# A change to a kernel

A Trainium2 kernel in raw Bass. Each change is traced through the code before it is run; then its result is given, and at the end why.

## The inputs

From the reference program:

~~~python
kernel_name = 'mk_gnn_preln_d2_gnn_r8_b9e438'
~~~

The reference program's inputs, by name, type and shape:

~~~text
x: float32 [6250, 128]
src: int32 [200000]
dst: int32 [200000]
edge_attr_64: float32 [200000, 64]
L0_gnn_W: float32 [128, 128]
L0_gnn_att: float32 [1, 4, 64]
L0_gnn_bias: float32 [128]
L1_gnn_W1: float32 [320, 256]
L1_gnn_b1: float32 [256]
L1_gnn_W2: float32 [256, 128]
L1_gnn_b2: float32 [128]
~~~

## The kernel

This version passes the check below. Parts that the changes do not touch are left out, as marked.

~~~python
from contextlib import ExitStack
import concourse.bass as bass
from concourse import mybir
F32 = mybir.dt.float32
BF16 = mybir.dt.bfloat16
I32 = mybir.dt.int32
F16 = mybir.dt.float16
ALU = mybir.AluOpType
ACT = mybir.ActivationFunctionType
X = mybir.AxisListType.X
P = 128
NODES, EDGES = 6250, 200000
D, HEADS, OC, ED, HID = 128, 4, 32, 64, 256
NB = -(-NODES // P)
NODES_P = NB * P
G = 8
GE = G * P
NG = -(-EDGES // GE)
EDGES_P = NG * GE
BLK = P // 2
NBK = NODES_P // BLK
NGS = -(-((EDGES + NBK * (P - 1)) // P) // (2 * G)) * 2
TILES = NGS * G
USED = (EDGES + NBK * (P - 1)) // P
TAIL_U = -(-(USED - (NGS - 1) * G) // 2)
SLOTS = TILES * P
LAST = (EDGES - (NG - 1) * GE) // G
EPS = 1e-5
SLOPE = 0.2
F_SD, F_LOW, F_DLOW, F_DHIGH, F_IDX, REC = ED, ED + 4, ED + 5, ED + 6, ED + 7, ED + 8
# ... lines 31 to 36 stand in the diff
R_FINE, R_DST, R_END, ROWS = NB + 8, NB + 24, 2 * NB + 24, 6
BIG, FAR = 3.0e38, -1.0e30
assert TILES % (2 * FILL) == 0 and NG == 4 * NB and R_END <= P and NGS % 2 == 0 and TILES % 4 == 0 and EDGES == (NG - 1) * GE + LAST * G
def pairs(eng, body, n):
# ... lines 41 to 55 left out
def first(k, n=1):
    return isinstance(k, int) and k < n
# ... lines 58 to 60 left out
class Chain:
    def __init__(self, eng, sem):
        self.eng, self.sem, self.n = eng, sem, 0
    def __call__(self, ins):
        self.n += 1
        ins.then_inc(self.sem, 1)
        self.eng.wait_ge(self.sem, self.n)
def row(ap, *dims):
    return ap.unsqueeze(1).to_broadcast(list(dims))
def col(ap, *dims):
    return ap.unsqueeze(len(dims) - 1).to_broadcast(list(dims))
def build(nc, x, src, dst, src_t, dst_t, ea, W, att, bias, W1, b1, W2, b2, out):
# ... lines 73 to 83 left out
    with ExitStack() as top:
# ... lines 85 to 90 left out
        iota = sb("iota", [P, P], F32)
        part = sb("part", [P, 1], F32)
        ident = sb("ident", [P, P], F32)
        ones = sb("ones", [P, P], F32)
# ... lines 95 to 98 left out
        wgt = sb("wgt", [P, HEADS, NB], F32)
# ... lines 100 to 105 left out
        with ExitStack() as edges:
# ... lines 107 to 114 left out
            high_two = sb("high_two", [P, NG, G, 2], BF16, edges)
# ... lines 116 to 134 left out
            s_ld = [sem(f"group_loaded{k}") for k in range(2)]
# ... lines 136 to 144 left out
            PRE = G * NB
# ... lines 146 to 169 left out
            with ExitStack() as ctx:
                FOUR, HB = 4, NB + 1
# ... lines 172 to 192 left out
                oh_low = sb("oh_low", [P, 2, FOUR, P, G], BF16, ctx)
                oh_high = sb("oh_high", [P, 2, FOUR, G, HB], BF16, ctx)
# ... lines 195 to 197 left out
                s_sb, s_fb, s_db = sem("source_digits"), sem("flat_source_digits"), sem("destination_digits")
# ... lines 199 to 230 left out
                def _(pool):
                    pool.iota(iota_i[:, :], [[1, P]], base=0, channel_multiplier=0).then_inc(s_iota, 1)
                    pool.iota(part_i[:, :], [[0, 1]], base=0, channel_multiplier=1).then_inc(s_iota, 1)
                    pool.memset(ones[:, :], 1.0).then_inc(s_iota, 1)
# ... lines 235 to 238 left out
                    pool.iota(pad[:, :, F_IDX].bitcast(I32), [[ROW_STEP, FILL]], base=0, channel_multiplier=1).then_inc(s_pad, 1)
                @block.vector
                def _(v):
# ... lines 242 to 274 left out
                    v.tensor_scalar(src_p, src_p, 7, None, ALU.arith_shift_right).then_inc(s_sb, 1)
                    v.wait_ge(s_sb, 1)
                    v.tensor_copy(low_src[:, :, :].rearrange("p g j -> p (g j)"), bits[0]).then_inc(s_dig, 1)
                    def onehots(it, par):
                        if not first(it, 2):
                            v.wait_ge(s_hist, it - 1)
                        of = low_src[:, bass.ds(it * FOUR, FOUR), :]
                        v.tensor_tensor(oh_low[:, par, :, :, :], of.unsqueeze(2).to_broadcast([P, FOUR, P, G]),
                                        iota_g[:, :, :].unsqueeze(1).to_broadcast([P, FOUR, P, G]), ALU.is_equal)
                        of = high_two[:, bass.ds(it * FOUR, FOUR), :, :].rearrange("p k j s -> p (k j) s")
                        v.tensor_tensor(oh_high[:, par, :, :, :].rearrange("p k j (a s) -> p (k j) a s", s=2),
                                        of.unsqueeze(2).to_broadcast([P, FOUR * G, HB // 2, 2]),
                                        iota_b[:, 0:HB].rearrange("p (a s) -> p a s", s=2).unsqueeze(1)
                                        .to_broadcast([P, FOUR * G, HB // 2, 2]), ALU.is_equal).then_inc(s_oh1, 1)
# ... lines 289 to 293 left out
                    v.tensor_scalar(bits[1], s_of, 7, None, ALU.arith_shift_right)
                    v.tensor_scalar(bits[2], s_of, 4, 7, ALU.arith_shift_right, ALU.bitwise_and)
                    v.tensor_scalar(bits[3], s_of, 15, None, ALU.bitwise_and).then_inc(s_fb, 1)
                    v.wait_ge(s_attl, 32)
                    for s in range(2):
                        v.tensor_tensor(wa[:, s, :, :], wx[:, 0:D].rearrange("p (h c) -> p h c", h=HEADS),
                                        attb[:, :, s, :], ALU.mult)
                    link(v.memset(head[:, :, :], 0.0))
                    v.tensor_reduce(wx[:, D:D + 2 * HEADS], wa[:, :, :, :].rearrange("p s h c -> p (s h) c"),
# ... lines 303 to 310 stand in the diff
                    v.tensor_scalar(bits[3], d_of, P - 1, None, ALU.bitwise_and).then_inc(s_fb, 1)
                    v.memset(eps_col[:, :], EPS).then_inc(s_eps, 1)
                    v.wait_ge(s_in, 16)
                    for b in range(NB):
                        v.bn_stats(bn[:, b, :], xs[:, b, :]).then_inc(s_bn, 1)
                    v.wait_ge(s_bn, NB)
                    v.tensor_tensor(pair[:, :, :], bn[:, :, 1:3], bn[:, :, 4:6], ALU.add)
                    link(v.tensor_tensor(st[:, 0, :], bn[:, :, 1], bn[:, :, 4], ALU.subtract))
                    link(v.scalar_tensor_tensor(out=st[:, 1, :], in0=st[:, 0, :], scalar=0.25, in1=st[:, 0, :], op0=ALU.mult, op1=ALU.mult))
                    v.scalar_tensor_tensor(out=st[:, 3, :], in0=pair[:, :, 1], scalar=1.0 / D, in1=st[:, 1, :],
                                           op0=ALU.mult, op1=ALU.add).then_inc(s_var, 1)
# ... lines 322 to 329 left out
                    v.wait_ge(s_ld[0], 96)
# ... lines 331 to 352 left out
                def _(pe):
                    def count(it, par):
                        pe.wait_ge(s_oh1, it + 1)
                        for k in range(FOUR):
                            for j in range(G):
                                mm = pe.matmul(cnt[:, PRE:PRE + NB], oh_low[:, par, k, :, j], oh_high[:, par, k, j, 0:NB],
                                               start=first(it) and k == 0 and j == 0,
                                               stop=isinstance(it, int) and it == NB - 1 and k == FOUR - 1 and j == G - 1,
                                               skip_group_check=True)
                        mm.then_inc(s_hist, 1)
                    def step(it, par, last=False):
# ... lines 364 to 388 left out
                def _(act):
# ... lines 390 to 395 left out
                    def digit_rows(k):
                        act.wait_ge(s_fb, k + 1)
                        for r in range(3):
                            ins = act.activation(rows[:, 3 * k + r, :], bits[1 + r], ACT.Copy)
# ... lines 400 to 448 left out
            with ExitStack() as ctx:
                NBANK, DEEP = G // 2, 4
# ... lines 451 to 535 left out
                def _(v):
# ... lines 537 to 603 left out
                    v.tensor_tensor(xb[:, :, :], xb[:, :, :], row(bias_b[:, :], P, NB, D), ALU.add).then_inc(s_xb, 1)
                @block.tensor
                def _(pe):
                    def matched(g, par, k):
# ... lines 608 to 611 left out
                        for j in range(HG):
                            of = hx[0:R_DST, par, (k * HG + j) * P:(k * HG + j + 1) * P]
                            mm = pe.matmul(rk[k][:, j * P:(j + 1) * P], of, of, start=False, stop=True, skip_group_check=True)
                        mm.then_inc(s_rk, 1)
                    def looked(g, par, b):
                        if not first(g):
                            pe.wait_ge(s_red, (g - 1) * NBANK + (b + 1))
                        for k in range(2):
                            j = 2 * b + k
                            slots = slice(j * P, (j + 1) * P)
                            to = lk[b][:, k * LK:(k + 1) * LK]
                            pe.matmul(to, hx[0:R_END, par, slots], mask[0:R_END, :], start=True, stop=False, skip_group_check=True)
                            of = tab[:, par, j - 1, :] if j else tab[:, 1 - par, G - 1, :]
                            pe.matmul(to[:, 0:NB], low[:, par, 0, slots], of, start=False, stop=True, skip_group_check=True)
                            mm = pe.matmul(to[:, NB:LK], low[:, par, 1, slots], tab_sd[:, :, :].rearrange("p h a -> p (h a)"),
                                           start=False, stop=True, skip_group_check=True)
                        mm.then_inc(s_lk, 1)
# ... lines 629 to 632 left out
                    def group(g, par, last=False):
# ... lines 634 to 644 left out
                        if first(g):
# ... lines 646 to 648 left out
                    group(NG - 1, 1, last=True)
        S = TILES
        pw = sb("pw", [P, NBK, HID], F32)
        agg = sb("agg", [P, NB, HID], F32)
# ... lines 653 to 659 stand in the diff
            with ExitStack() as ctx:
                CH = 4
                SC = S // CH
                FW = F_IDX - F_SD
                fld = agg_flat[:, 0:S * FW].rearrange("p (s f) -> p s f", f=FW)
                line = [agg_flat[:, h * S:(h + 1) * S] for h in range(HEADS + 1)]
                hd = sb("hd", [P, S, HF], F32, ctx)
                low_out = sb("low_out", [P, S], I32, ctx)
                lowrow = sb("lowrow", [P, S], BF16, ctx)
# ... lines 669 to 680 left out
                part4 = S // 4
# ... lines 682 to 684 left out
                s_hd, s_ch, s_e0 = sem("heads_loaded"), sem("softmax_chain"), sem("carry_zeroed")
                s_endr, s_endt, s_carr, s_cart = sem("ends_ready"), sem("ends_turned"), sem("carry_ready"), sem("carry_turned")
                s_mr, s_exp = sem("max_taken"), sem("exp_ready")
                s_dn, s_ln, s_fin = sem("sums_spread"), sem("log_ready"), sem("log_weight_ready")
# ... lines 689 to 694 stand in the diff
                    for k in range(CH):
                        sp.dma_start(fld[:, k * SC:(k + 1) * SC, :], recs[:, k * SC:(k + 1) * SC, F_SD:F_IDX]).then_inc(s_in[k], 16)
                    sp.wait_ge(s_lr, 1)
                    sp.dma_start(low_row_d.rearrange("(p c) -> p c", p=P), lowrow[:, :]).then_inc(s_ls, 16)
                    sp.wait_ge(s_ls, 16)
                @block.gpsimd
                def _(pool):
                    pool.iota(low_in[:, :], [[1, TILES]], base=0, channel_multiplier=0).then_inc(s_pi, 1)
                    for a in range(NB):
                        pool.indirect_dma_start(head_d, bass.IndirectOffsetOnAxis(ap=head_i[:, a:a + 1], axis=0),
                                                head[:, a, :], None).then_inc(s_heads, 16)
                @block.tensor
                def _(pe):
                    def turned(k, both):
                        pe.wait_ge(s_endr, k + 1)
                        mm = pe.transpose(tps[0][0:HEADS, 0:P], ends[:, 0, :], ident[:, :])
                        if both:
                            mm = pe.transpose(tps[1][0:HEADS, 0:P], ends[:, 1, :], ident[:, :])
                        mm.then_inc(s_endt, 1)
                    def back(k, both):
                        pe.wait_ge(s_carr, k + 1)
                        mm = pe.transpose(tps[2][:, 0:HEADS], carT[:, 0, 0:P], ident[0:HEADS, 0:HEADS])
                        if both:
                            mm = pe.transpose(tps[2][:, HEADS:2 * HEADS], carT[:, 1, 1:P + 1], ident[0:HEADS, 0:HEADS])
                        mm.then_inc(s_cart, 1)
                    pe.wait_ge(s_ge, 1)
                    for k in range(4):
                        mm = pe.matmul(bp[k][0:HALF_ROW + 1, 0:part4], ones[0:NBK, 0:HALF_ROW + 1],
                                       rest[0:NBK, k * part4:(k + 1) * part4], start=True, stop=True)
                    mm.then_inc(s_bp, 1)
# ... lines 725 to 729 left out
                def _(act):
                    act.wait_ge(s_heads, 16 * NB)
                    act.dma_start(hd[:, :, :], head_d[0:SLOTS, :].rearrange("(p c) f -> p c f", p=P)).then_inc(s_hd, 16)
                    for k in range(CH):
# ... lines 734 to 740 stand in the diff
                        act.activation(sc[:, h, :], sc[:, h, :], ACT.Exp, scale=-1.0).then_inc(s_exp, 1)
                    act.wait_ge(s_mr, HEADS + 1)
                    act.activation(fall[:, :, :], peak[:, 1, :, :], ACT.Exp).then_inc(s_exp, 1)
                    for h in range(HEADS):
                        act.wait_ge(s_dn, h + 1)
# ... lines 746 to 754 stand in the diff
                    v.memset(tiny[:, :], 1e-30)
                    v.memset(fwd[:, S:S + 1], 0.0)
                    v.memset(flagT[:, :, :], 0.0)
                    v.memset(carT[:, :, :], 0.0).then_inc(s_e0, 1)
                    v.wait_ge(s_e0, 1)
                    v.wait_ge(s_pi, 1)
                    v.tensor_scalar(rest[:, :], low_in[:, :], last[:, 0:1], None, ALU.is_ge).then_inc(s_ge, 1)
                    v.wait_ge(s_bp, 1)
                    link(v.memset(blk[:, :], 0))
                    for row_at, to in ((0, 0), (HALF_ROW, 1)):
                        for k in range(4):
                            ins = v.tensor_scalar(blk[row_at:row_at + 1, to + k * part4:to + (k + 1) * part4],
# ... lines 767 to 775 left out
                    v.tensor_copy(ends[:, 1, :], fwd[:, 0:1].to_broadcast([P, HEADS])).then_inc(s_endr, 1)
                    for h in range(HEADS):
                        ins = v.tensor_tensor_scan(al[:, h, :], fwd[:, 0:S], hd[:, :, h], 0.0, ALU.mult, ALU.add)
# ... lines 779 to 783 left out
                    v.tensor_copy(ends[:, 0, :], al[:, :, S - 1]).then_inc(s_endr, 1)
# ... lines 785 to 787 left out
                    def exchange(k, op, both):
                        v.wait_ge(s_endt, k + 2)
                        for s in range(1 + both):
                            ins = v.tensor_copy(endsT[:, s, :], tps[s][0:HEADS, 0:P])
                        link(ins)
                        ins = v.tensor_tensor_scan(carT[:, 0, 1:P + 1], flagT[:, 0, 0:P], endsT[:, 0, :], 0.0, ALU.mult, op)
                        if both:
                            link(v.tensor_tensor_scan(carT[:, 1, 0:P][:, ::-1], flagT[:, 2, 0:P][:, ::-1], endsT[:, 1, ::-1], 0.0,
                                                      ALU.mult, op))
                            ins = v.tensor_tensor(carT[:, 1, 0:P], carT[:, 1, 0:P], flagT[:, 1, 0:P], ALU.mult)
                        ins.then_inc(s_carr, 1)
# ... lines 799 to 819 left out
                    for h in range(HEADS):
                        ins = v.scalar_tensor_tensor(out=al[:, h, :], in0=from_first[:, :], scalar=car[:, 0, h:h + 1], in1=al[:, h, :],
                                                     op0=ALU.mult, op1=ALU.add)
                    link(ins)
                    for k in range(CH):
                        v.wait_ge(s_in[k], 16)
                        at = slice(k * SC, (k + 1) * SC)
                        for h in range(HEADS):
                            ins = v.tensor_tensor(al[:, h, at], al[:, h, at], fld[:, at, h], ALU.add)
# ... lines 829 to 831 left out
                        for h in range(HEADS):
                            ins = v.tensor_tensor_scan(hd[:, at, h], no_head[:, at], al[:, h, at],
                                                       hd[:, k * SC - 1:k * SC, h] if k else 0.0, ALU.mult, ALU.max)
                        link(ins)
                    def spread(h):
                        return v.tensor_tensor_scan(sc[:, h, ::-1], next_no_head[:, ::-1], hd[:, ::-1, h], 0.0, ALU.mult, ALU.max)
                    for h in range(HEADS):
                        ins = spread(h)
# ... lines 840 to 844 left out
                    v.wait_ge(s_ld, CH)
                    for h in range(HEADS):
                        v.tensor_tensor(al[:, h, :], al[:, h, :], sc[:, h, :], ALU.subtract).then_inc(s_mr, 1)
# ... lines 848 to 852 left out
                    v.tensor_tensor(peak[:, 1, :, :], peak[:, 0, :, :], peak[:, 1, :, :], ALU.subtract).then_inc(s_mr, 1)
                    for h in range(HEADS):
                        v.wait_ge(s_exp, h + 1)
                        link(v.tensor_tensor(sc[:, h, :], sc[:, h, :], rest[:, :], ALU.mult))
                        link(v.tensor_tensor(sc[:, h, :], sc[:, h, :], line[h], ALU.add))
                        ins = v.tensor_tensor_scan(hd[:, :, h], no_head, sc[:, h, :], 0.0, ALU.mult, ALU.add)
                    link(ins)
                    for h in range(HEADS):
                        spread(h).then_inc(s_dn, 1)
                    v.wait_ge(s_dn, HEADS)
                    v.tensor_copy(piece[:, 0, 0, :], hd[:, S - 1, 0:HEADS])
                    link(v.tensor_copy(piece[:, 0, 1, :], sc[:, :, 0]))
                    v.wait_ge(s_exp, HEADS + 1)
                    link(v.tensor_tensor(piece[:, 1, :, :], piece[:, 0, :, :], fall[:, :, :], ALU.mult))
                    v.tensor_copy(ends[:, :, :], piece[:, 1, :, :]).then_inc(s_endr, 1)
                    exchange(2, ALU.add, True)
                    carried(2, True)
                    whole(piece[:, 1, :, :], piece[:, 1, :, :], ALU.add)
                    v.engine_nop().then_inc(s_dn, 1)
                    v.wait_ge(s_ln, HEADS + 1)
# ... lines 873 to 884 stand in the diff
        with ExitStack() as ctx:
            PG = G // 2
            SIZES = (2, 3, 6, 10, 14, 14)
# ... lines 888 to 892 left out
            chunk = [slice(b, e) for b, e in zip(starts, ENDS)]
            ea_in = sb("g_ea", [P, 2, G, ED], F32, ctx)
            aux = sb("g_aux", [P, 2, G, REC - F_LOW], F32, ctx)
            lrow = sb("g_lrow", [P, 2, GE], BF16, ctx)
# ... lines 897 to 902 left out
            tp = [pb(f"g_tp{k}", ctx) for k in range(2)]
            hp = [pb(f"g_hp{k}", ctx) for k in range(4)]
            ap = [pb(f"g_ap{k}", ctx) for k in range(2)]
# ... lines 906 to 914 stand in the diff
            hid_flat = hid[:, :, :, :].rearrange("p u k f -> p (u k f)")
            w1 = carve(qg_flat, 0, 2 * HID).rearrange("p (s f) -> p s f", s=2)
            pqrow = carve(qg_flat, 2 * HID, RING * 2 * HID).rearrange("p (s f) -> p s f", s=RING)
            hb = carve(qg_flat, (2 + 2 * RING) * HID, 2 * D).rearrange("p (s d) -> p s d", s=2)
            hT = carve(qg_flat, (3 + 2 * RING) * HID, 2 * P).rearrange("p (s d) -> p s d", s=2)
            b1_b = carve(hid_flat, 0, HID)
            bn = carve(hid_flat, HID, NB * 6).rearrange("p (b f) -> p b f", f=6)
            mv = carve(hid_flat, HID + NB * 6, NB * 2).rearrange("p (b f) -> p b f", f=2)
            st = carve(hid_flat, HID + NB * 8, 3 * NB).rearrange("p (k b) -> p k b", k=3)
            eps_col, warm = carve(hid_flat, HID + NB * 11, 1), carve(hid_flat, HID + NB * 11 + 1, 1)
            d_hi, d_w, d_acc = sem("e_high_ready"), sem("e_weights_ready"), sem("e_multiplied")
            d_dist, d_lo = sem("e_distances_ready"), sem("e_low_ready")
            s_x, s_hh, s_par = sem("x_loaded"), sem("h_loaded"), sem("l1_weights_loaded")
            s_pw, s_wg, s_nc = sem("w1c_loaded"), sem("sums_moved"), sem("l1_norm_chain")
# ... lines 929 to 938 left out
            s_const, s_dist, s_neg = sem("g_constants"), sem("g_distances_ready"), sem("g_minus_ready")
# ... lines 940 to 942 left out
            def _(sp):
                def load(g, par):
# ... lines 945 to 948 left out
                    sp.dma_start(ea_in[:, par, :, :], recs[:, :, 0:ED]).then_inc(s_ld[par], 16)
                    if not first(g, 2):
                        sp.wait_ge(s_dist, (g - 1) * 2)
                    sp.dma_start(lrow[ED:P, par, :], low_row_d.rearrange("(g e) -> g e", e=GE)[one, :]
                                 .to_broadcast([BLK, GE])).then_inc(s_lr[par], 16)
# ... lines 954 to 961 left out
                sp.dma_start(b1_b[:, :], b1.rearrange("(o f) -> o f", o=1).to_broadcast([P, HID])).then_inc(s_par, 16)
                sp.dma_start(w1[:, :, :], W1[0:2 * D, :].rearrange("(s d) f -> d s f", s=2)).then_inc(s_par, 16)
                sp.dma_start(w2[:, :, :], W2.rearrange("(s p) d -> p s d", p=P)).then_inc(s_w2, 16)
                sp.dma_start(b2_b[:, :], b2.rearrange("(o f) -> o f", o=1).to_broadcast([P, D])).then_inc(s_w2, 16)
                load(0, 0)
                load(1, 1)
                for i in range(PAIRS):
                    lo, hi = 2 * i, min(2 * i + 2, NB)
                    at, n = lo % RING, hi - lo
                    sp.wait_ge(s_qm, hi)
                    sp.dma_start(q_d[lo * P:hi * P, :].rearrange("(b p) f -> p b f", p=P), pqrow[:, at:at + n, HID:2 * HID]
                                 ).then_inc(s_qs[i % (RING // 2)], 16)
                    sp.wait_ge(s_pm, hi)
# ... lines 975 to 986 left out
            def _(pool):
                for k in range(RING // 2):
                    pool.wait_ge(s_qs[k], 48 * pairs_in(k))
                def gather(g, par):
                    pool.wait_ge(s_ix[par], (g - par) * 8 + 16)
                    pool.sem_inc(s_go2, 1)
                    for j in range(G if not isinstance(g, int) or g < NGS - 1 else 2 * TAIL_U):
                        if j % 2 == 0 and not first(g, 2):
                            pool.wait_ge(s_hid, (g - 2) * PG + (j // 2 + 1))
                            pool.sem_inc(s_go2, 1)
                        pool.indirect_dma_start(qg[:, par, j, :], None, q_d,
                                                bass.IndirectOffsetOnAxis(ap=aux[:, par, j, F_IDX - F_LOW:REC - F_LOW].bitcast(I32), axis=0)
                                                ).then_inc(s_q[par][j // 2], 16)
# ... lines 1000 to 1019 stand in the diff
                v.wait_ge(s_x, 16)
# ... lines 1021 to 1028 stand in the diff
                    link(v.tensor_tensor(by_head, by_head, wgt[:, :, bs].rearrange("p h b -> p b h").unsqueeze(3)
                                         .to_broadcast([P, n, HEADS, OC]), ALU.mult))
                    v.tensor_tensor(x2[:, bs, :], x2[:, bs, :], hh[:, bs, :], ALU.add).then_inc(s_xa, 1)
                    v.wait_ge(s_xa, c + 1)
# ... lines 1033 to 1053 left out
                def p_row(b):
# ... lines 1055 to 1057 left out
                    v.tensor_tensor(pqrow[:, b % RING, 0:HID], hp[b % 4][:, 0:HID], b1_b[:, :], ALU.add).then_inc(s_pm, 1)
# ... lines 1059 to 1070 left out
                def onehot(g, par, half):
                    for j in range(half * HG, (half + 1) * HG):
                        ins = v.tensor_scalar(oh[:, par, j, :], iota[:, :], aux[:, par, j, 0:1], None, ALU.is_equal)
                    ins.then_inc(s_oh, 1)
                def add(g, par, u):
# ... lines 1076 to 1080 left out
                    v.tensor_tensor(qg[:, par, 2 * u:2 * u + 2, :], hp[u][:, :].rearrange("p (k f) -> p k f", k=2),
                                    qg[:, par, 2 * u:2 * u + 2, :], ALU.add).then_inc(s_pre, 1)
# ... lines 1083 to 1087 left out
                def collect(g, j, b):
# ... lines 1089 to 1091 left out
                    to = agg[:, bass.ds(b, 1), :].rearrange("p o f -> p (o f)")
                    v.tensor_tensor(to, to, ap[j // 2 % 2][:, j % 2 * HID:(j % 2 + 1) * HID], ALU.add).then_inc(s_agg, 1)
# ... lines 1094 to 1109 left out
                v.memset(one_col[:, :], 1.0).then_inc(s_const, 1)
# ... lines 1111 to 1119 left out
                with v.Fori(1, NGS // 2 - 1) as i:
                    group(i * 2, 0)
                    group(i * 2 + 1, 1)
                group(NGS - 2, 0)
                group(NGS - 1, 1, last=True)
                for j, b in enumerate(node_blocks(NGS * G - 5) + node_blocks(NGS * G - 1, 1), 3):
                    collect(NGS - 1, j, b)
            @block.scalar
            def _(act):
# ... lines 1129 to 1144 stand in the diff
                    act.activation(st[:, 0, chunk[c]], mv[:, chunk[c], 1], ACT.Sqrt, bias=eps_col[:, 0:1]).then_inc(s_std, 1)
                def normed(b):
                    if b in starts:
                        act.wait_ge(s_rstd, starts.index(b) + 1)
                    if b >= 2:
                        act.wait_ge(s_t, b - 1)
                    act.activation(hb[:, b % 2, :], x2[:, b, :], ACT.Relu, bias=st[:, 2, b:b + 1], scale=st[:, 1, b:b + 1]).then_inc(s_h, 1)
                def q_row(b):
# ... lines 1153 to 1155 left out
                    act.activation(pqrow[:, b % RING, HID:2 * HID], hp[b % 4][:, HID:2 * HID], ACT.Copy).then_inc(s_qm, 1)
# ... lines 1157 to 1159 left out
                for b in range(NB):
# ... lines 1161 to 1163 left out
                    act.activation(hT[:, b % 2, :], tp[b % 2][:, 0:P], ACT.Copy).then_inc(s_hT, 1)
# ... lines 1165 to 1173 left out
                def turned(g, par, k):
# ... lines 1175 to 1177 left out
                    act.activation(mix[0:ED, par, k:G:2, :], tp[par][k * ED:(k + 1) * ED, :].rearrange("p (j e) -> p j e", j=PG),
                                   ACT.Copy).then_inc(s_eaT, 1)
                def distance(g, par, half):
# ... lines 1181 to 1183 left out
                    act.activation(mix[ED:P, par, half * HG:(half + 1) * HG, :].rearrange("p j q -> p (j q)"),
                                   lrow[ED:P, par, cols], ACT.Abs, bias=minus[ED:P, 0, 0:1]).then_inc(s_dist, 1)
                def turned_onehot(g, par, half):
                    act.wait_ge(s_dist, g * 2 + (half + 1))
                    at = mix[ED:P, par, half * HG:(half + 1) * HG, :].rearrange("p j q -> p (j q)")
                    act.activation(at, at, ACT.Relu, bias=one_col[ED:P, 0:1], scale=-1.0).then_inc(s_ohT, 1)
                def group(g, par, last=False):
                    for u in range(PG):
                        if not first(g):
                            act.wait_ge(s_ap, (g - 1) * PG + (u + 1))
                        act.wait_ge(s_pre, g * PG + (u + 1))
                        act.activation(hid[:, u, :, :], qg[:, par, 2 * u:2 * u + 2, :], ACT.Relu).then_inc(s_hid, 1)
                        if not last:
                            if 1 <= u < 3:
                                turned_onehot(g + 1, 1 - par, u - 1)
                            if u < 2:
# ... lines 1200 to 1206 stand in the diff
                turned(0, 0, 0)
                turned(0, 0, 1)
                act.wait_ge(s_xs, 16 * NC)
                act.activation(agg[:, NB // 2:NB, :].rearrange("p b (s d) -> p (b s) d", d=P),
                               row(ones[:, :], P, 2 * (NB - NB // 2), P), ACT.Copy, scale=0.0).then_inc(s_az, 1)
                group(0, 0)
                group(1, 1)
                with act.Fori(1, NGS // 2 - 1) as i:
                    group(i * 2, 0)
                    group(i * 2 + 1, 1)
                group(NGS - 2, 0)
                group(NGS - 1, 1, last=True)
            @block.tensor
# ... lines 1220 to 1232 stand in the diff
                def turn_block(b):
                    if b >= 2:
                        pe.wait_ge(s_hT, b - 1)
                    pe.wait_ge(s_h, b + 1)
# ... lines 1237 to 1247 left out
                def turn(g, par):
                    pe.wait_ge(s_ld[par], (g - par) * 8 + 16)
# ... lines 1250 to 1252 left out
                    for u in range(PG):
                        mm = pe.transpose(tp[par][:, u * P:(u + 1) * P], ea_in[:, par, 2 * u:2 * u + 2, :].rearrange("p j f -> p (j f)"),
                                          ident[:, :])
                    mm.then_inc(s_tp, 1)
# ... lines 1257 to 1261 left out
                def hidden(g, par, u, b):
# ... lines 1263 to 1268 left out
                    for k in range(2):
                        mm = pe.matmul(hp[u][:, k * HID:(k + 1) * HID], mix[:, par, 2 * u + k, :],
                                       pw[:, bass.ds(b[k], 1), :].rearrange("p o f -> p (o f)"), start=True, stop=True)
                    mm.then_inc(s_hp, 1)
                def summed(g, par, u, begin=False):
# ... lines 1274 to 1278 left out
                    for k in range(2):
                        mm = pe.matmul(ap[u % 2][:, k * HID:(k + 1) * HID], oh[:, par, 2 * u + k, :], hid[:, u, k, :],
                                       start=True, stop=True)
                    mm.then_inc(s_ap, 1)
                def group(g, par, last=False):
                    for u in range(PG):
                        if u % 2 == 0:
                            four = blocks_of(g, u)
                        if u == PG - 1:
                            summed(g, par, 0, begin=first(g))
                        elif not first(g):
                            summed(g - 1, 1 - par, u + 1, begin=first(g - 1))
                        hidden(g, par, u, four[2 * (u % 2):2 * (u % 2) + 2])
# ... lines 1292 to 1298 stand in the diff
                pe.wait_ge(s_pw, 16)
                group(0, 0)
                group(1, 1)
                with pe.Fori(1, NGS // 2 - 1) as i:
                    group(i * 2, 0)
                    group(i * 2 + 1, 1)
                group(NGS - 2, 0)
                group(NGS - 1, 1, last=True)
                for u in range(1, PG):
                    summed(NGS - 1, 1, u)
        with ExitStack() as ctx:
            DEEP = 2
# ... lines 1311 to 1314 left out
            parts, stores = (0, 4, 12, 24, 36, NB), (0, 18, 32, 41, 46, NODES // P)
            s_in = [sem(f"o_rows_loaded{k}") for k in range(len(parts) - 1)]
# ... lines 1317 to 1321 left out
            def _(sp):
                rows_of = lambda a, lo, hi: a[lo * P:hi * P, :].rearrange("(b p) d -> p b d", p=P)
                for k in range(len(parts) - 1):
                    sp.dma_start(x2[:, parts[k]:parts[k + 1], :], rows_of(x2_d, parts[k], parts[k + 1])).then_inc(s_in[k], 16)
# ... lines 1326 to 1332 left out
            def _(v):
                def biased(b):
                    if b in parts:
                        v.wait_ge(s_in[parts.index(b)], 16)
                    v.scalar_tensor_tensor(out=x2[:, b, :], in0=b2_b[:, :], scalar=deg[:, b:b + 1], in1=x2[:, b, :],
                                           op0=ALU.mult, op1=ALU.add).then_inc(s_b2, 1)
                v.wait_ge(s_w2, 32)
                biased(0)
                for b in range(NB):
# ... lines 1342 to 1345 left out
                    v.tensor_tensor(x2[:, b, :], x2[:, b, :], op[b % 4][:, 0:D], ALU.add).then_inc(s_x, 1)
# ... lines 1347 to 1355 left out
            def _(pe):
                def turn(b):
# ... lines 1358 to 1360 left out
                    for s in range(2):
                        mm = pe.transpose(tp[b % DEEP][:, s * P:(s + 1) * P], agg[:, b, s * P:(s + 1) * P], ident[:, :])
                    mm.then_inc(s_t, 1)
                turn(0)
                pe.wait_ge(s_w2, 32)
                for b in range(NB):
# ... lines 1367 to 1371 left out
                    for s in range(2):
                        mm = pe.matmul(op[b % 4][:, 0:D], aT[:, b % DEEP, s, :], w2[:, s, :], start=(s == 0), stop=(s == 1))
                    mm.then_inc(s_op, 1)
def kernel(x, src, dst, edge_attr_64, L0_gnn_W, L0_gnn_att, L0_gnn_bias, L1_gnn_W1, L1_gnn_b1, L1_gnn_W2, L1_gnn_b2):
# ... lines 1376 to 1385 left out
    src_p, dst_p = padded(src, EDGES_P, NODES_P), padded(dst, EDGES_P, NODES_P)
# ... lines 1387 to 1398 left out
~~~

## The check

Each version is built for the chip and then run in the instruction-level simulator with its race detector on. The run must end, and the outputs must be finite and agree with the reference within bounds. A version can fail by a data race, a semaphore race, a deadlock, NaN or inf, wrong values, a read of memory that it has not written, or a refusal by the build. The simulator fills memory that was never written with NaN and refuses most reads of bytes that still belong to an earlier tile.

## Change 1, to the kernel above

~~~diff
--- before.py
+++ after.py
@@ -31,6 +31,7 @@
 FILL = 26
 ROW_STEP = (NODES_P - P) // FILL
 HF = HEADS + 1
+QTR, NQ, THREE = 32, NODES_P // 32, 3
 HALF_ROW = 32
 HG = G // 2
 LK = HF * NB
@@ -303,8 +304,8 @@
                                     X, ALU.add).then_inc(s_wx, 1)
                     v.wait_ge(s_dstl, 16)
                     v.wait_ge(s_row, 1)
-                    v.tensor_scalar(bits[0], dst_p, P - 1, None, ALU.bitwise_and)
-                    v.tensor_scalar(src_p, dst_p, 7, None, ALU.arith_shift_right).then_inc(s_db, 1)
+                    v.tensor_scalar(bits[0], dst_p, QTR - 1, None, ALU.bitwise_and)
+                    v.tensor_scalar(src_p, dst_p, 5, None, ALU.arith_shift_right).then_inc(s_db, 1)
                     v.wait_ge(s_flatd, 16)
                     v.tensor_scalar(bits[1], d_of, 7, None, ALU.arith_shift_right)
                     v.tensor_scalar(bits[2], s_of, P - 1, None, ALU.bitwise_and)
@@ -653,7 +654,11 @@
         pw_flat = pw[:, :, :].rearrange("p b f -> p (b f)")
         agg_flat = agg[:, :, :].rearrange("p b f -> p (b f)")
         al, sc = (pw_flat[:, k * HEADS * S:(k + 1) * HEADS * S].rearrange("p (h s) -> p h s", h=HEADS) for k in range(2))
-        low_dst, high_dst, from_first, to_last, rest, low_in = (pw_flat[:, k * S:(k + 1) * S] for k in range(2 * HEADS, 2 * HEADS + 6))
+        rest, low_in, low_half, high_dst, from_first, to_last = (pw_flat[:, k * S:(k + 1) * S] for k in range(2 * HEADS, 2 * HEADS + 6))
+        halved_bf = low_half.bitcast(BF16)
+        low_dst = halved_bf[:, 0:S]
+        high_two = halved_bf[:, S:2 * S].rearrange("p (g j s) -> p g j s", j=HG, s=2)
+        thirds = pw_flat[:, HEADS * S:(2 * HEADS + 2) * S].bitcast(BF16).rearrange("p (k h s) -> p k h s", k=THREE, h=HEADS)
         fwd = pw_flat[:, (2 * HEADS + 6) * S:(2 * HEADS + 7) * S + 1]
         low_in = low_in.bitcast(I32)
         with ExitStack() as soft:
@@ -689,6 +694,8 @@
                 s_lr, s_ls, s_ld = sem("lowrow_ready"), sem("lowrow_stored"), sem("dst_digits_ready")
                 block = ctx.enter_context(nc.Block())
                 recs = rec_d.rearrange("(p c) f -> p c f", p=P)
+                ORDER = [("log", 0), ("log", 1)] + [s for h in range(2, HEADS) for s in (("rest", h - 2), ("log", h))] + [
+                    ("rest", HEADS - 2), ("rest", HEADS - 1)]
                 LOW, DLOW, DHIGH = F_LOW - F_SD, F_DLOW - F_SD, F_DHIGH - F_SD
                 @block.sync
                 def _(sp):
@@ -734,7 +741,11 @@
                         act.wait_ge(s_in[k], 16)
                         at = slice(k * SC, (k + 1) * SC)
                         act.activation(low_dst[:, at], fld[:, at, DLOW], ACT.Copy)
-                        act.activation(high_dst[:, at], fld[:, at, DHIGH], ACT.Copy).then_inc(s_ld, 1)
+                        act.activation(high_dst[:, at], fld[:, at, DHIGH], ACT.Copy)
+                        gs = slice(k * SC // G, (k + 1) * SC // G)
+                        by_group = fld[:, at, DHIGH].rearrange("p (g j) -> p g j", j=G)
+                        act.activation(high_two[:, gs, :, :], by_group[:, :, HG:G].unsqueeze(3).to_broadcast([P, SC // G, HG, 2]),
+                                       ACT.Copy).then_inc(s_ld, 1)
                     for h in range(HEADS):
                         act.wait_ge(s_mr, h + 1)
                         act.activation(line[h], al[:, h, :], ACT.Exp)
@@ -746,9 +757,19 @@
                         act.activation(line[h], sc[:, h, :], ACT.Ln, bias=tiny[:, 0:1]).then_inc(s_ln, 1)
                     act.wait_ge(s_dn, HEADS + 1)
                     act.activation(piece[:, :, :, :], piece[:, :, :, :], ACT.Ln, bias=tiny[:, 0:1]).then_inc(s_ln, 1)
-                    for h in range(HEADS):
-                        act.wait_ge(s_fin, h + 1)
-                        act.activation(al[:, h, :], al[:, h, :], ACT.Exp)
+                    def weight(h):
+                        act.wait_ge(s_fin, ORDER.index(("log", h)) + 1)
+                        act.activation(al[:, h, :], al[:, h, :], ACT.Exp).then_inc(s_exp, 1)
+                        act.wait_ge(s_exp, HEADS + 2 + h)
+                        act.activation(thirds[:, 0, h, :], al[:, h, :], ACT.Copy).then_inc(s_ln, 1)
+                    def second(h):
+                        act.wait_ge(s_fin, ORDER.index(("rest", h)) + 1)
+                        act.activation(thirds[:, 1, h, :], al[:, h, :], ACT.Copy).then_inc(s_mr, 1)
+                    for h in range(HEADS + 1):
+                        if h < HEADS:
+                            weight(h)
+                        if h:
+                            second(h - 1)
                 @block.vector
                 def _(v):
                     link = Chain(v, s_ch)
@@ -873,12 +894,23 @@
                     link(v.tensor_tensor(piece[:, 0, :, :], piece[:, 1, :, :], piece[:, 0, :, :], ALU.subtract))
                     link(v.tensor_tensor(piece[:, 0, :, :], piece[:, 0, :, :], peak[:, 1, :, :], ALU.subtract))
                     link(v.tensor_scalar(piece[:, 0, 0, :], piece[:, 0, 0, :], one_run[:, 0:1], None, ALU.mult))
-                    for h in range(HEADS):
+                    def log_weight(h):
                         link(v.scalar_tensor_tensor(out=line[h], in0=from_first[:, :], scalar=piece[:, 0, 1, h:h + 1], in1=line[h],
                                                     op0=ALU.mult, op1=ALU.add))
                         link(v.scalar_tensor_tensor(out=line[h], in0=to_last[:, :], scalar=piece[:, 0, 0, h:h + 1], in1=line[h],
                                                     op0=ALU.mult, op1=ALU.add))
                         v.tensor_tensor(al[:, h, :], al[:, h, :], line[h], ALU.subtract).then_inc(s_fin, 1)
+                    def after_first(h):
+                        v.wait_ge(s_ln, HEADS + 2 + h)
+                        v.tensor_tensor(al[:, h, :], al[:, h, :], thirds[:, 0, h, :], ALU.subtract).then_inc(s_fin, 1)
+                    def after_second(h):
+                        v.wait_ge(s_mr, HEADS + 2 + h)
+                        v.tensor_tensor(thirds[:, 2, h, :], al[:, h, :], thirds[:, 1, h, :], ALU.subtract)
+                    for step, h in ORDER:
+                        (log_weight if step == "log" else after_first)(h)
+                        if step == "rest" and h:
+                            after_second(h - 1)
+                    after_second(HEADS - 1)
         w2 = sb("w2", [P, 2, D], F32)
         b2_b = sb("b2_b", [P, D], F32)
         s_w2 = sem("w2_loaded")
@@ -906,9 +938,12 @@
             s_ld, s_lr, s_ix = ([sem(f"g_{n}_loaded{k}") for k in range(2)] for n in ("attributes", "rows", "index"))
             acc = ap[0]
             carve = lambda flat, at, n: flat[:, at:at + n]
-            oh_w = carve(pw_flat, HEADS * S, 4 * G * HEADS * NB).rearrange("p (k j h a) -> p k j h a", k=4, j=G, h=HEADS)
-            oh_low = carve(pw_flat, (2 * HEADS + 2) * S, 4 * GE).rearrange("p (k j q) -> p k j q", k=4, j=G)
-            oh_high = carve(pw_flat, (2 * HEADS + 2) * S + 4 * GE, 4 * G * NB).rearrange("p (k j a) -> p k j a", k=4, j=G)
+            WORDS = THREE * HEADS * QTR * G // 2
+            spread = carve(pw_flat, 0, 4 * WORDS).bitcast(BF16).rearrange("p (k c q j) -> p k c q j", k=4, q=QTR, j=G)
+            oh_low = carve(pw_flat, 4 * WORDS, 4 * QTR * G // 2).bitcast(BF16).rearrange("p (k q j) -> p k q j", k=4, j=G)
+            oh_high = carve(pw_flat, (2 * HEADS + 4) * S, 4 * G * NQ // 2).bitcast(BF16).rearrange("p (k j a) -> p k j a", k=4, j=G)
+            spare = carve(pw_flat, (2 * HEADS + 6) * S, (QTR * G + NQ) // 2).bitcast(BF16)
+            low_of, high_of = spare[:, 0:QTR * G].rearrange("p (q j) -> p q j", j=G), spare[:, QTR * G:QTR * G + NQ]
             x2 = carve(agg_flat, 0, NB * D).rearrange("p (b d) -> p b d", d=D)
             hh = carve(agg_flat, NB * D, NB * D).rearrange("p (b d) -> p b d", d=D)
             qg_flat = qg[:, :, :, :].rearrange("p k j f -> p (k j f)")
@@ -1000,20 +1035,31 @@
                 pairs(pool, gather, NGS - 2)
                 gather(NGS - 2, 0)
                 gather(NGS - 1, 1)
+            def quarters(copy, h):
+                for q in range(HEADS):
+                    ins = copy(wgt[q * QTR:(q + 1) * QTR, h, :], acc[h * QTR:(h + 1) * QTR, q:NQ:HEADS])
+                return ins
             @block.vector
             def _(v):
                 def weigh(g, at):
-                    tile = lambda a: a[:, bass.ds(g * G, G)]
                     if not first(g, 4):
                         v.wait_ge(d_acc, g - 3)
-                    v.tensor_tensor(oh_high[:, at, :, :], col(tile(high_dst), P, G, NB), row(iota[:, 0:NB], P, G, NB),
-                                    ALU.is_equal).then_inc(d_hi, 1)
-                    v.tensor_tensor(oh_low[:, at, 0:HG, :], col(low_dst[:, bass.ds(g * G, HG)], P, HG, P),
-                                    row(iota[:, :], P, HG, P), ALU.is_equal)
+                    v.tensor_tensor(oh_low[:, at, :, :], row(low_dst[:, bass.ds(g * G, G)], P, QTR, G), low_of, ALU.is_equal
+                                    ).then_inc(d_hi, 1)
+                    v.tensor_tensor(oh_high[:, at, HG:G, :].rearrange("p j (a s) -> p j a s", s=2),
+                                    high_two[:, bass.ds(g, 1), :, :].rearrange("p o j s -> p (o j) s").unsqueeze(2)
+                                    .to_broadcast([P, HG, NQ // 2, 2]),
+                                    high_of.rearrange("p (a s) -> p a s", s=2).unsqueeze(1).to_broadcast([P, HG, NQ // 2, 2]),
+                                    ALU.is_equal)
                     v.wait_ge(d_hi, g + 1)
-                    v.tensor_tensor(oh_w[:, at, :, :, :], oh_high[:, at, :, :].unsqueeze(2).to_broadcast([P, G, HEADS, NB]),
-                                    al[:, :, bass.ds(g * G, G)].rearrange("p h j -> p j h")
-                                    .unsqueeze(3).to_broadcast([P, G, HEADS, NB]), ALU.mult).then_inc(d_w, 1)
+                    parts = thirds[:, :, :, bass.ds(g * G, G)].rearrange("p k h j -> p (k h) j")
+                    v.tensor_tensor(spread[:, at, :, :, :], row(oh_low[:, at, :, :].rearrange("p q j -> p (q j)"), P, THREE * HEADS, QTR * G)
+                                    .rearrange("p c (q j) -> p c q j", j=G),
+                                    parts.unsqueeze(2).to_broadcast([P, THREE * HEADS, QTR, G]), ALU.mult).then_inc(d_w, 1)
+                v.tensor_copy(low_of, col(iota[:, 0:QTR], P, QTR, G))
+                v.tensor_copy(high_of[:, 0:P], iota[:, :])
+                v.tensor_scalar(high_of[:, P:NQ], iota[:, 0:NQ - P], float(P), None, ALU.add).then_inc(s_const, 1)
+                v.wait_ge(s_const, 1)
                 quads(v, weigh, NGS)
                 link = Chain(v, s_nc)
                 v.memset(eps_col[:, :], EPS).then_inc(s_eps, 1)
@@ -1021,8 +1067,10 @@
                 v.wait_ge(s_par, 32)
                 v.wait_ge(s_hh, 16)
                 v.wait_ge(d_acc, NGS)
-                v.tensor_copy(wgt[:, :, :].rearrange("p h a -> p (h a)"), acc[:, 0:HEADS * NB]).then_inc(s_wg, 1)
-                v.wait_ge(s_wg, 1)
+                for h in range(2):
+                    ins = quarters(v.tensor_copy, h)
+                ins.then_inc(s_wg, 1)
+                v.wait_ge(s_wg, 2)
                 def add_messages(c):
                     bs, n = chunk[c], SIZES[c]
                     by_head = hh[:, bs, :].rearrange("p b (h c) -> p b h c", h=HEADS)
@@ -1129,16 +1177,20 @@
                 def turned_low(g, at):
                     if not first(g, 4):
                         act.wait_ge(d_acc, g - 3)
-                    for j in range(HG, G):
-                        ins = act.activation(oh_low[:, at, j, :], iota[:, :], ACT.Abs, bias=low_dst[:, bass.ds(g * G + j, 1)], scale=-1.0)
+                    for j in range(HG):
+                        ins = act.activation(oh_high[:, at, j, :], high_of, ACT.Abs, bias=high_dst[:, bass.ds(g * G + j, 1)], scale=-1.0)
                     ins.then_inc(d_dist, 1)
                     act.wait_ge(d_dist, g + 1)
-                    act.activation(oh_low[:, at, HG:G, :], oh_low[:, at, HG:G, :], ACT.Relu, bias=ones[:, 0:1], scale=-1.0
+                    act.activation(oh_high[:, at, 0:HG, :], oh_high[:, at, 0:HG, :], ACT.Relu, bias=ones[:, 0:1], scale=-1.0
                                    ).then_inc(d_lo, 1)
+                act.wait_ge(s_const, 1)
                 quads(act, turned_low, NGS)
                 act.wait_ge(s_eps, 1)
                 act.activation(warm, ones[:, 0:1], ACT.Sqrt)
                 act.wait_ge(d_acc, NGS)
+                for h in range(2, HEADS):
+                    ins = quarters(lambda to, of: act.activation(to, of, ACT.Copy), h)
+                ins.then_inc(s_wg, 1)
                 act.dma_start(pw[0:ED, :, :], W1[2 * D:2 * D + ED, :].unsqueeze(1).to_broadcast([ED, NBK, HID])).then_inc(s_pw, 16)
                 def root(c):
                     act.wait_ge(s_mv, ENDS[c])
@@ -1200,7 +1252,7 @@
                                 distance(g + 1, 1 - par, u)
                         if 1 <= u < 3 and not last:
                             turned(g + 1, 1 - par, u - 1)
-                act.wait_ge(s_const, 1)
+                act.wait_ge(s_const, 2)
                 for half in range(2):
                     distance(0, 0, half)
                     turned_onehot(0, 0, half)
@@ -1220,13 +1272,14 @@
             def _(pe):
                 def weighted(g, at):
                     pe.wait_ge(d_w, g + 1)
-                    for j in range(G):
-                        if j == HG:
+                    for j in [*range(HG, G), *range(HG)]:
+                        if j == 0:
                             pe.wait_ge(d_lo, g + 1)
-                        mm = pe.matmul(acc[:, 0:HEADS * NB], oh_low[:, at, j, :],
-                                       oh_w[:, at, j, :, :].rearrange("p h a -> p (h a)"),
-                                       start=first(g) and j == 0, stop=isinstance(g, int) and g == NGS - 1 and j == G - 1,
-                                       skip_group_check=True)
+                        for k in range(THREE):
+                            mm = pe.matmul(acc[:, 0:NQ], spread[:, at, k * HEADS:(k + 1) * HEADS, :, j].rearrange("p h q -> p (h q)"),
+                                           oh_high[:, at, j, :], start=first(g) and j == HG and k == 0,
+                                           stop=isinstance(g, int) and g == NGS - 1 and j == HG - 1 and k == THREE - 1,
+                                           skip_group_check=True)
                     mm.then_inc(d_acc, 1)
                 quads(pe, weighted, NGS)
                 pe.wait_ge(s_par, 32)
@@ -1292,7 +1345,7 @@
                         if u == 0 and not last:
                             turn(g + 1, 1 - par)
                 turn(0, 0)
-                pe.wait_ge(s_wg, 1)
+                pe.wait_ge(s_wg, 2)
                 pe.wait_ge(s_qm, NB)
                 for k in range(RING // 2):
                     pe.wait_ge(s_qs[k], 48 * pairs_in(k))
~~~

### Trace

**1. Hunks in order.**
- Constants: `QTR=32`, `NQ=6272//32=196`, `THREE=3`.
- Edge block: destination digits become `& 31` and `>> 5`.
- Carving of `pw`: `rest`, `low_in` and others move; `low_dst` becomes bf16; `high_two` is rebound; `thirds` is new.
- `ORDER`: a new step list.
- ACT load loop: a third activation writes `high_two`; `s_ld` moves to it.
- ACT weights: `weight`/`second` use `s_fin`, `s_exp`, `s_ln`, `s_mr`.
- Vector: `log_weight`, `after_first`, `after_second`.
- Next context: `spread`, `oh_low`, `oh_high`, `spare` over `pw`.
- `quarters`, a new `weigh`, and `s_const` and `s_wg` now counting to 2.
- ACT `turned_low` now builds `oh_high`; PE makes three matmuls per tile column into `acc[:, 0:NQ]`.

**2. Sizes.** NB = 49, NBK = 98, NGS = 208, S = 1664. `pw` has 98·256 = 25088 words. Offsets: `al` 0, `sc` 4S, `rest` 8S, `low_in` 9S, `low_half` 10S, `high_dst` 11S, `from_first` 12S, `to_last` 13S, `fwd` 14S to 24961. That fits. `thirds` spans 4S to 10S, which is 12S bf16 = 3·4·S. `high_two` gets S bf16 as 208·4·2 = 1664. The shapes close.

**3. Rebinding `high_two`.** The histogram uses an earlier `high_two`. Does `onehots` see the wrong tensor? The assignment comes later in `build`, after the edges blocks are traced, so the earlier body has already emitted its instructions.

**4. Digits.** For dst = 6249, low = 9 and high = 195. Padded edges carry `NODES_P` = 6272, so high = 196, outside 0..195. All are exact in bf16. The lines that copy the digits into the records, and the pad records' digits, are left out. The flat digits `bits[1]` and `bits[3]` keep 7 and P-1.

**5. ACT load loop.** SC = 416, so `gs` runs 0:52, 52:104, ..., 156:208. `by_group[:, :, HG:G]` is [P,52,4], broadcast to [P,52,4,2], matching `high_two[:, gs, :, :]`. ACT later overwrites `fld` through `line[h]`, but only behind `act.wait_ge(s_mr, h + 1)`, and Vector raises `s_mr` only after `v.wait_ge(s_ld, CH)`, so after ACT's own reads. `s_ld` still gets one increment per k, so `v.wait_ge(s_ld, CH)` can be met.

**6. Do the moved counts agree?** `s_exp` stands at HEADS+1 = 5 before `weight(0)`, which waits for 6 after its own increment, and h = 3 waits for 9. `s_ln` stands at 5 (four lines and `piece`), and `after_first(h)` waits for 6+h. `s_mr` stands at 5 from Vector; ACT waited for `s_mr` HEADS+1 before adding its own, so the two engines' increments are ordered, and `after_second(h)` waits for 6+h. `s_fin` is incremented by Vector alone, in `ORDER`.

**7. Can the two queues block each other?** `ORDER` is log0, log1, rest0, log2, rest1, log3, rest2, rest3.
- ACT: weight0 needs `s_fin` 1, weight1 2, second0 3, weight2 4, second1 5, weight3 6, second2 7, second3 8.
- Vector: rest0 needs weight0. rest1 needs weight1, then `after_second(0)` needs second0, which needs `s_fin` 3 only. rest2 needs weight2 (4), then second1 (5). rest3 needs weight3 (6), then second2 (7). Finally second3 (8).

Each requirement is already issued ahead, so the chain runs to its end.

**8. Data order on `al`.** The in-place Exp waits for the `log` increment; the copy to `thirds[:, 0]` waits for `s_exp`; the subtract waits for `s_ln`; ACT's second copy waits for the `rest` increment; the last subtract waits for `s_mr`. Vector's read of its own `al` write in `after_second` is thus ordered through ACT. The Trainium skill's Vector page names a semaphore as one cure for a stale same-engine read-after-write, and such a wait is present.

**9. Does `thirds` trample live data?** Parts 0 and 1 cover `sc`. Its last readers are ACT's `Ln` and Vector's `piece` copy, the latter followed by links before any `s_fin`. Part 2 covers `rest` and `low_in`, written by Vector after its own `sc * rest` products; PE's read of `rest` closed at `v.wait_ge(s_bp, 1)`. No printed later reader remains; any in the left-out lines is not visible.

**10. Carving in the next context.** WORDS = 3·4·32·8/2 = 1536. `spread` takes 6144 words, and `oh_low` 512 more, ending at 6656 = 4S, exactly where `thirds` starts. `oh_high` starts at 12S and takes 3136 of 3328 words. `spare` starts at 14S with 226 words. `low_dst`, `high_two` and `high_dst` at 10S..12S are left alone. `al` is no longer read.

**11. `weigh`.** `low_of` is [P,32,8] with value q; `row(low_dst...)` is [P,32,8]. `high_of` is 0..127, then 128..195. `v.wait_ge(s_const, 1)` covers the three prelude writes for Vector, `act.wait_ge(s_const, 1)` for ACT. `parts` merges k and h (strides 4S and S) into 12, and `spread` has c = 12. The one-hot is read after `d_hi` g+1. At g = 4 both writers wait for `d_acc` ≥ 1, so slot 0 is free; at g = 207 they wait for 204. Vector writes `oh_high` j 4..7, ACT j 0..3: disjoint.

**12. PE.** j runs 4..7, 0..3; `d_lo` is waited at j = 0, before ACT's half is read, and `d_w` covers Vector's half. The stationary slice has h stride 256 and q stride 8, so it merges to 128 columns. Both operands are bf16; the output is 196 fp32, inside one bank. `start` falls on the first matmul only (j = HG, k = 0), `stop` on the last (j = 3, k = 2). The three thirds keep about fp32 precision, so values should hold.

**13. Evacuation.** Row h·32+q, column 4b+r is node 128b+32r+q. `wgt[r*32:(r+1)*32, h, :]` takes `acc[h*32:(h+1)*32, r:196:4]`, 49 columns each: correct. A shift of partitions between input and output also occurs in `turned`, `tp[par][k * ED:...]` into `mix[0:ED...]`, and the starts are multiples of 32. Vector reads quadrants 0 and 1 while ACT may read 2 and 3 of the same bank. Is that a collision? The Trainium skill's PSUM page reports that different quadrants of one bank run clean, so it is not by that rule.

**14. `s_wg`, `s_const`.** `s_wg` gets one increment from Vector and one from ACT; both printed waits ask for 2, so either arrival order gives the same meaning. ACT's copies need `s_eps`, which Vector gives before its own wait. PE reuses `ap[0]` only after 2. `pw` is reloaded by ACT after `d_acc` NGS, which follows every reader. `one_col` raises `s_const` to 2, and ACT's later wait became 2. Waits in left-out lines cannot be checked.

**15. Weighing.** No printed line yields a fault. The riskiest access is the shared read of `acc` by Vector and ACT, closed by the split `range(2)` / `range(2, HEADS)` into separate quadrants. Next is `thirds` over `sc` and `rest`, closed by the `s_fin` waits and Vector's own links. What remains is the unseen digit copy and pad records. The forecast is a pass.

Verdict before the run: it passes the check (chance of passing: 83 in 100).

### Result

The version passed the check. It also gave the right result on a Trainium2 chip.

## Why change 1 passed

A near version failed with a data race:

~~~text
PsumBankConflict: PSUM bank conflict (core 0): Activation READ(g_ap0) and the earlier DVE READ(g_ap0) both use PSUM bank 6, partitions 0-31, and nothing orders them: the earlier instruction is DVE instruction #3749 and engine Activation is only synchronized with DVE instructions through #3747.
Prior Instruction I-3511 : DVE TensorCopy out=[dt.float32@wgt_set+6272:[[196, 32], [1, 49]]] in=[dt.float32@g_ap0_set+1:[[512, 32], [4, 49]]] 
Current Instruction I-4853 : ACT Activation wait:S[e_multiplied]>=208 out=[dt.float32@wgt_set+12544:[[196, 32], [1, 49]]] in=[dt.float32@g_ap0_set+2:[[512, 32], [4, 49]], 0, 1, 0] func=ActivationFunctionType.Copy 
~~~

From that version to this one:

~~~diff
--- before.py
+++ after.py
@@ -1036,6 +1036,6 @@
                 gather(NGS - 2, 0)
                 gather(NGS - 1, 1)
-            def quarter(copy, h, lo, hi):
-                for q in range(lo, hi):
+            def quarters(copy, h):
+                for q in range(HEADS):
                     ins = copy(wgt[q * QTR:(q + 1) * QTR, h, :], acc[h * QTR:(h + 1) * QTR, q:NQ:HEADS])
                 return ins
@@ -1068,6 +1068,6 @@
                 v.wait_ge(s_hh, 16)
                 v.wait_ge(d_acc, NGS)
-                for h in range(HEADS):
-                    ins = quarter(v.tensor_copy, h, 0, 2)
+                for h in range(2):
+                    ins = quarters(v.tensor_copy, h)
                 ins.then_inc(s_wg, 1)
                 v.wait_ge(s_wg, 2)
@@ -1189,6 +1189,6 @@
                 act.activation(warm, ones[:, 0:1], ACT.Sqrt)
                 act.wait_ge(d_acc, NGS)
-                for h in range(HEADS):
-                    ins = quarter(lambda to, of: act.activation(to, of, ACT.Copy), h, 2, HEADS)
+                for h in range(2, HEADS):
+                    ins = quarters(lambda to, of: act.activation(to, of, ACT.Copy), h)
                 ins.then_inc(s_wg, 1)
                 act.dma_start(pw[0:ED, :, :], W1[2 * D:2 * D + ED, :].unsqueeze(1).to_broadcast([ED, NBK, HID])).then_inc(s_pw, 16)
~~~

The easiest break is the evacuation of `acc`, one PSUM bank that Vector and ACT now both read, with the `d_acc` wait ahead of each and nothing that orders the two reads. Vector takes `for h in range(2)`, and ACT `for h in range(2, HEADS)`. The source rows are `acc[h * QTR:(h + 1) * QTR, q:NQ:HEADS]`, so h picks the partitions: Vector reads 0 to 63, ACT 64 to 127. No bank and quadrant is shared.

The near version split q instead: both engines looped `for h in range(HEADS)`, Vector with q 0 and 1, ACT with q 2 and 3. q picks only the columns, so both read every quadrant. The message names the pair: a DVE read at `g_ap0_set+1` and an Activation read at `g_ap0_set+2`, both in bank 6, partitions 0-31, unordered. Output offsets 6272 (partition 32) and 12544 (partition 64) of `wgt` match q = 1 and q = 2 with h = 0.

The deciding rule stands on the Trainium skill's PSUM page: two engines on one bank and 32-partition quadrant collide, two reads and disjoint columns included, while different quadrants run clean. The message agrees. By that page, where the two reads overlap in time, the near version would raise an error on the chip and mostly read wrong data; no chip run of it is shown.

The trace in hindsight. The forecast was right; step 13 decided it, setting Vector's quadrants 0 and 1 against ACT's 2 and 3, and step 15 named this access the riskiest.



Recounted: `thirds` runs 4S to 10S, 6144 + 512 = 6656 = 4S, `oh_high` 4·8·196/2 = 3136 words, `spare` 226. The waits in `ORDER` also check.

Steps 4, 9 and 14 left doubts on cut lines: the digit copy and pad records, later readers of `rest`, and unseen waits. The pass and the right chip result settle these as far as this run's values and ordering reach.

To carry over. When the evacuation of one PSUM bank is divided between Vector and ACT without a wait between them, check that the dividing index selects the source's 32-partition quadrants, not its columns; reads against reads collide too.
